# A change to a kernel

A Trainium2 kernel in raw Bass for eight cores. Each change is traced through the code before it is run; then its result is given, and at the end why.

## The inputs

From the reference program:

~~~python
kernel_name = 'mk_adj_resnorm_d2_adj_256_ad6de9'
~~~

The reference program's inputs, by name, type and shape, before any split over the cores:

~~~text
x: float32 [16, 1024, 256]
adj: float32 [16, 1024, 1024]
L0_gnn_W1: float32 [5, 256, 512]
L0_gnn_b1: float32 [5, 512]
L0_gnn_W2: float32 [5, 512, 256]
L0_gnn_b2: float32 [5, 256]
L0_gnn_fusion_w: float32 [5]
L1_gnn_w_se: float32 [3, 256]
L1_gnn_b_se: float32 [3]
L1_gnn_conv1_w: float32 [256, 256, 1]
L1_gnn_bn1_g: float32 [256]
L1_gnn_bn1_b: float32 [256]
L1_gnn_bn1_m: float32 [256]
L1_gnn_bn1_v: float32 [256]
L1_gnn_conv2_w: float32 [256, 256, 17]
L1_gnn_bn2_g: float32 [256]
L1_gnn_bn2_b: float32 [256]
L1_gnn_bn2_m: float32 [256]
L1_gnn_bn2_v: float32 [256]
L1_gnn_w_msg: float32 [256, 256]
L1_gnn_b_msg: float32 [256]
L1_gnn_w_ih: float32 [768, 512]
L1_gnn_b_ih: float32 [768]
L1_gnn_w_hh: float32 [768, 256]
L1_gnn_b_hh: float32 [768]
~~~

## The kernel

This version passes the check below. Parts that the changes do not touch are left out, as marked.

~~~python
from contextlib import ExitStack
import numpy as np
import concourse.bass as bass
from concourse import mybir
P = 128
NCORES = 8
NB, N, D = 16, 1024, 256
B = NB // NCORES
DC = D // P
NT = N // P
H2 = N // 2
DH = 512
# ... lines 13 to 37 left out
    def sem(self, name):
        return self.ctx.enter_context(self.nc.semaphore(f"{self.tag}_{name}"))
# ... lines 40 to 55 left out
def whole_program(nc, t):
    with ExitStack() as ctx:
# ... lines 58 to 67 left out
        xhi = f.xhi = x_place.sb("xhi", [P, B, DC, N], F32R)
        xlo = f.xlo = x_place.sb("xlo", [P, B, DC, N], F32R)
# ... lines 70 to 77 left out
        f.taps = region(4 * 4 * DC * 3 * D)
        taps_place = Region(nc, f.taps.end, 4 * 4 * DC * 3 * D)
# ... lines 80 to 113 left out
        hT = Region(nc, f.taps.end + 3 * 4 * DC * 3 * D, 4 * DC * 3 * D).sb("hT", [P, NG, HC, GR])
        sup2 = Region(nc, f.taps.end + 2 * 4 * DC * 3 * D, 4 * DC * 3 * D).sb("sup2", [GR, NG, D])
# ... lines 116 to 118 left out
        w1_place = Region(nc, f.taps.end + 4 * DC * 3 * D, 4 * DC * 3 * D)
# ... lines 120 to 123 left out
        mv = g.sb("mv", [P, B, NT, 2])
        mark = g.sb("mark", [P, 1])
        veps, rstd, negmean, offset = [g.sb(n, [P, B, NT]) for n in ("veps", "rstd", "negmean", "offset")]
        f.spare = region(nc.sbuf_usable_end // 32 * 32 - at[0])
        ident = f.spare.sb("ident", [P, P])
        bn = f.spare.sb("bn", [P, 2, 4, DC])
        bnp = f.spare.sb("bnp", [P, 2, DC])
        scale = f.spare.sb("scale", [P, 2, DC])
        shift = f.spare.sb("shift", [P, 2, DC])
        minus_scale = f.spare.sb("minus_scale", [P, DC])
        half = f.half = f.spare.sb("half", [P, B * NT])
        pY = [m.bank(f"pY{k}") for k in range(4)]
        pT = [m.bank(f"pT{k}") for k in range(2)]
        pH = [m.bank(f"pH{k}") for k in range(2)]
        ld = m.sem("x0T_loaded")
        gl = m.sem("group_constants_loaded")
        il = m.sem("ident_loaded")
        x_ld = [m.sem(f"x_loaded{k}") for k in range(4)]
        cl = m.sem("conv_constants_loaded")
        w1l = [m.sem(f"w1_loaded{k}") for k in range(NG)]
        w2l = [m.sem(f"w2_loaded{k}") for k in range(NG)]
        b1l = m.sem("b1_loaded")
        b2l = m.sem("b2_loaded")
        wl = m.sem("taps_loaded")
        x_st = m.sem("x1_stored")
        hset = m.sem("half_set")
        pads = m.sem("pads_zeroed")
        dve = m.sem("dve_chain")
        pw = m.sem("degree_powered")
        an = m.sem("adj_rows_normed")
        tr = m.sem("adj_transposed")
        nt = m.sem("nadjT_ready")
        wm = m.sem("fusion_max")
        we = m.sem("fusion_exp")
        gm = m.sem("group_multiplied")
        gr = m.sem("group_bank_read")
        om = m.sem("group_out_multiplied")
        orr = m.sem("group_out_read")
        ar = m.sem("group_out_weighted")
        fr_g = m.sem("group_fused")
        bst = m.sem("bn_stats_done")
        bag = m.sem("mean_var_done")
        fadd = m.sem("fused_added")
        vep = m.sem("var_eps_done")
        rst = m.sem("rstd_done")
        x1r = m.sem("x1_ready")
        xt = m.sem("x1_transposed")
        xhr = m.sem("x1T_hi_ready")
        xlr = m.sem("x1T_lo_ready")
        cw = m.sem("conv1_weights_split")
        c1 = m.sem("conv1_multiplied")
        hr = m.sem("h_ready")
        chain = m.sem("bn_chain")
        pows = m.sem("bn_powered")
        gs0 = m.sem("first_pairs_summed")
# ... lines 179 to 184 stand in the diff
        dr0 = m.sem("D_first_half_ready")
        dr = m.sem("D_ready")
        dh = m.sem("D_hi_ready")
        dl = m.sem("D_lo_ready")
        c2 = m.sem("conv2_multiplied")
        mr0 = m.sem("M_first_ready")
        sr = m.sem("sums_ready")
        yi = m.sem("y_set")
        ya = m.sem("y_added")
        yr = m.sem("y_ready")
        PS = (1, 0, 2)
        SUMS = [(c, j, 3 * a + max(0, k - 1)) for a, c in enumerate(PS) for k, j in enumerate((0, 3, 1, 2))]
        NS, ND = len(SUMS), 9
        ADDS = {0: (0,), 3: (1,), 1: (0, 1), 2: (0, 1)}
        START = {j: [(0, 0), (1, 1), (0, 3)] for j in (0, 1, 2)} | {3: [(1, 0), (0, 2), (1, 3)]}
        LAST_USE = [max(n for n, sm in enumerate(SUMS) if sm[2] == k) for k in range(ND)]
        OPS = [(n, odd, co) for n, sm in enumerate(SUMS) if n > 1 for odd in ADDS[sm[1]] for co in range(DC)]
        OPS_TO = [sum(o[0] <= n for o in OPS) for n in range(NS)]
        STREAM_AT = {LAST_USE[k - SLOTS] + 1: k for k in range(SLOTS, ND)}
        DW = PQ - 1
        PHASES = [((0,), range(4, 8)), ((1,), range(4, 8)), ((0, 1), range(1, 4)), ((0, 1), range(0, 1))]
        PHASE_TILES = [[(b, k) for b in bs for k in ks] for bs, ks in PHASES]
        TILES_TO = [sum(len(p) for p in PHASE_TILES[:n + 1]) for n in range(len(PHASES))]
        UNITS = [((0,), range(4, 8), 4), ((1,), range(4, 8), 8), ((0,), range(1, 4), 11), ((1,), range(1, 4), 14),
                 ((0, 1), range(0, 1), 16)]
        NU = len(UNITS)
        X1_STORES = 16 * sum(len(u[0]) for u in UNITS)
        def span(e):
            bs, ks, _n = UNITS[e]
            return slice(bs[0], bs[-1] + 1), slice(ks[0] * P, (ks[-1] + 1) * P)
        def part_of(bank, e):
            bs, ks, _n = UNITS[e]
            return bank[:, 0:len(bs) * len(ks) * P].rearrange("p (b w) -> p b w", b=len(bs))
        def taps(c, i):
            if c == 1:
                return pairs[:].rearrange("p c k n -> p (c k) n")[:, i::3, :]
# ... lines 221 to 227 stand in the diff
            return pY[FILLS.index((step, k)) % 4]
        def x_bank(e, ci):
            return pY[ci] if e in (2, 4) else pT[ci]
        def h_bank(e, c):
            return pY[2 + c] if e % 2 else pH[c]
        def all_groups(x):
            return x[:, :].unsqueeze(2).to_broadcast([GR, NG, GR])
        f.NS, f.ND, f.pY, f.pT, f.pH = NS, ND, pY, pT, pH
        f.taps_split, f.multiplied, f.streams, f.y_added, f.y_ready = wo, c2, dr, ya, yr
        nodes_sync, nodes_gpsimd, nodes_scalar, nodes_vector, nodes_tensor = nodes_stage(nc, t, m, f)
        with nc.Block() as block:
            @block.sync
            def _(sp):
                def load_x(e):
                    q, nh = e % 2, 1 - e // 2
                    sp.dma_start(x1[:, q, 4 * nh:4 * nh + 4, :], t["x"][q][:, 4 * nh:4 * nh + 4, :]).then_inc(x_ld[e], 16)
                sp.dma_start(x0T[:], t["l0_xT"]).then_inc(ld, 16)
                for k in range(NG):
                    sp.dma_start(w1[:, k], t["l0_w1"][:, k]).then_inc(w1l[k], 16)
                    if k == 0:
                        sp.dma_start(small[:], t["l0_small"]).then_inc(gl, 16)
                load_x(0)
                sp.dma_start(w1stage[:], t["conv1_w"]).then_inc(cl, 16)
                sp.dma_start(bn[:], t["bn"]).then_inc(cl, 16)
                for k in range(NG):
                    sp.dma_start(w2[k], t["l0_w2"][:, k]).then_inc(w2l[k], 16)
                    if k == 0:
                        sp.dma_start(b2[:], t["l0_b2"]).then_inc(b2l, 16)
                for e in range(1, 4):
                    load_x(e)
                for i in range(DC):
                    sp.dma_start(even[:, i, :, :], t["conv2_w"][:, i, 0::2, :]).then_inc(wl, 16)
                    sp.dma_start(odd[:, i, 0:TAPS // 2, :], t["conv2_w"][:, i, 1::2, :]).then_inc(wl, 16)
                nodes_early, nodes_late = nodes_sync(sp)
                nodes_early()
                for bs, ks, ready in UNITS:
                    sp.wait_ge(x1r, ready)
                    for b in bs:
                        at = slice(ks[0], ks[-1] + 1)
                        sp.dma_start(t["x1"][b][:, at, :], x1[:, b, at, :]).then_inc(x_st, 16)
                sp.wait_ge(x_st, X1_STORES)
                nodes_late()
            @block.gpsimd
            def _(pool):
                nc.gpsimd.memset(ghalf[:, :], -0.5).then_inc(hset, 1)
                nc.gpsimd.memset(half[:, :], -0.5).then_inc(hset, 1)
                nc.gpsimd.memset(odd[:, :, NPAIR - 1, :], 0.0).then_inc(pads, 1)
                nc.gpsimd.memset(h4[:, :, :, 0:PAD // 4], 0.0).then_inc(pads, 1)
                nc.gpsimd.memset(h4[:, :, :, (PAD + N) // 4:HQ], 0.0).then_inc(pads, 1)
                pool.wait_ge(hset, 2)
                def rstd_of(ph):
                    bs, ks = PHASES[ph]
                    at = (slice(None), slice(bs[0], bs[-1] + 1), slice(ks[0], ks[-1] + 1))
                    pool.wait_ge(vep, 2 * ph + 2)
                    h = half[:, 0:len(bs) * len(ks)].rearrange("p (b k) -> p b k", b=len(bs))
# ... lines 283 to 288 stand in the diff
                rstd_of(0)
                pool.wait_ge(chain, 1)
                nc.gpsimd.tensor_tensor(bnp[:].rearrange("p a c -> p (a c)"), scale[:].rearrange("p a c -> p (a c)"),
# ... lines 292 to 297 stand in the diff
            def _(act):
                def taps_high(n):
                    src, inner = tap_source(n)
                    if n == 1:
                        act.wait_ge(gs, 1)
# ... lines 303 to 310 stand in the diff
                    for b, k in PHASE_TILES[ph]:
                        nc.scalar.activation(x1[:, b, k, :], x1[:, b, k, :], ACT.Identity, scale=rstd[:, b, k:k + 1],
                                             bias=offset[:, b, k:k + 1]).then_inc(x1r, 1)
                def high_x(e):
                    bs, cols = span(e)
                    for ci in range(DC):
                        act.wait_ge(xt, DC * e + ci + 1)
                        nc.scalar.copy(xhi[:, bs, ci, cols], part_of(x_bank(e, ci), e)).then_inc(xhr, 1)
                def relu_h(e):
                    bs, cols = span(e)
                    at = slice((PAD + cols.start) // 4, (PAD + cols.stop) // 4)
                    for c in range(DC):
                        if e == 0:
                            act.wait_ge(chain, 4)
                        act.wait_ge(c1, DC * e + c + 1)
                        nc.scalar.activation(h4[:, 2 * c + bs.start:2 * c + bs.stop, :, at],
                                             part_of(h_bank(e, c), e).rearrange("p b (w r) -> p b r w", r=4), ACT.Relu,
                                             scale=scale[:, 0, c:c + 1], bias=shift[:, 0, c:c + 1]).then_inc(hr, 1)
                def await_fill(step, k):
                    act.wait_ge(gm, ACT_FILLS.index((step, k)) + 1)
                    return bank_of(step, k)
                def read_sup1(k):
                    nc.scalar.copy(sup1[:, k, :], await_fill("U", k)[0:GR, :]).then_inc(gr, 1)
                def relu_group(k):
                    bank = await_fill("H", k)
                    for e in range(HC):
                        ins = nc.scalar.activation(hT[:, k, e, :], bank[:, e * GR:(e + 1) * GR], ACT.Relu,
                                                   bias=b1[:, k, e:e + 1])
                    ins.then_inc(gr, 1)
                def read_sup2(k):
                    nc.scalar.copy(sup2[:, k, :], await_fill("S", k)[0:GR, 0:D]).then_inc(gr, 1)
                read_group = {"U": read_sup1, "H": relu_group, "S": read_sup2}
                def weight_out(k):
                    act.wait_ge(orr, k + 1)
                    if k >= 3:
                        act.wait_ge(fr_g, k - 1)
                    out = fused if k == 0 else act2[:, k % 2]
                    nc.scalar.activation(out[:, :, :], pre[:, k % 2], ACT.Relu, scale=wmem[0:GP, k:k + 1]).then_inc(ar, 1)
                def high_d(k):
                    a = k % SLOTS
                    for i in range(DC):
                        if k == 0 and i == 0:
                            act.wait_ge(dr0, 1)
                        else:
                            act.wait_ge(dr, k + 1)
                        ch = slice(2 * i, 2 * i + 2)
                        nc.scalar.copy(Dhi[:, a, ch, :, 0:DW], Dt[:, a, ch, :, 0:DW]).then_inc(dh, 1)
                def first_sums(n):
                    if n == 0:
                        act.wait_ge(x_st, X1_STORES)
                    for co in range(DC):
# ... lines 362 to 367 stand in the diff
                act.dma_start(b1[:], t["l0_b1"]).then_inc(b1l, 16)
                act.wait_ge(wm, 1)
                nc.scalar.activation(wexp[:, :], fw, ACT.Exp, bias=wmax[:, :], accum_out=wsum[:, :]).then_inc(we, 1)
                act.wait_ge(b1l, 16)
                for step, k in ACT_FILLS:
                    read_group[step](k)
                    if step == "S" and k >= 2:
                        weight_out(k - 2)
                    if (step, k) == ("U", 4):
                        act.wait_ge(cl, 32)
                        nc.scalar.copy(w1hi[:], w1stage[:]).then_inc(cw, 1)
                    if (step, k) == ("H", 0):
                        scale_x(0)
                    if (step, k) == ("H", 4):
                        scale_x(1)
                    if (step, k) == ("S", 3):
                        high_x(0)
                high_x(1)
                weight_out(3)
                weight_out(4)
                scale_x(2)
                relu_h(0)
                high_x(2)
                scale_x(3)
                high_x(3)
                relu_h(1)
                high_x(4)
                relu_h(2)
                relu_h(3)
                relu_h(4)
                high_d(0)
                taps_high(1)
                for k in range(1, SLOTS):
                    high_d(k)
                for n in range(NS):
                    if n in (1, 2):
                        first_sums(n - 1)
                    if n == NS - 2:
                        hi_rows(0, 0)
                    if 1 <= n < NS - 1:
                        taps_high(n + 1)
                    if n in STREAM_AT:
# ... lines 410 to 415 stand in the diff
                        hi_rows(0, 1)
                exps(0, 0)
                exps(0, 1)
                for k in range(2):
                    hi_msg(0, k)
                    hi_A(0, k)
                exps(0, 2)
                for k in range(2, NT // 2):
                    hi_msg(0, k)
                for n in first_gate_weights:
                    weights_high(n)
                nodes_late()
            @block.vector
            def _(v):
                (nodes_early, square_s, operands, low_msg, mask, weights_low, first_gate_weights,
                 nodes_late) = nodes_vector(v)
                links = [0]
                def link(ins):
                    links[0] += 1
                    ins.then_inc(dve, 1)
                    v.wait_ge(dve, links[0])
                def norm(ph):
                    bs, ks = PHASES[ph]
                    at = (slice(None), slice(bs[0], bs[-1] + 1), slice(ks[0], ks[-1] + 1))
                    for b, k in PHASE_TILES[ph]:
                        nc.vector.bn_stats(stats[:, b, k, :], x1[:, b, k, :]).then_inc(bst, 1)
                    v.wait_ge(bst, TILES_TO[ph])
                    nc.vector.memset(mark[:, :], 0.0)
                    for b, k in PHASE_TILES[ph]:
                        nc.vector.bn_aggr(mv[:, b, k, :], stats[:, b, k, :]).then_inc(bag, 1)
                    v.wait_ge(bag, TILES_TO[ph])
                    nc.vector.tensor_scalar(veps[at], mv[at + (1,)], EPS, None, ALU.add).then_inc(vep, 1)
                    nc.vector.tensor_scalar(negmean[at], mv[at + (0,)], -1.0, None, ALU.mult).then_inc(vep, 1)
                def bn_coefficients():
                    v.wait_ge(cl, 32)
                    nc.vector.tensor_scalar(scale[:, :, :], bn[:, :, 3, :], EPS, None, ALU.add).then_inc(chain, 1)
                    v.wait_ge(pows, 1)
                    nc.vector.tensor_tensor(scale[:, :, :], bn[:, :, 0, :], bnp[:, :, :], ALU.mult).then_inc(chain, 1)
                    v.wait_ge(chain, 2)
                    nc.vector.tensor_tensor(shift[:, :, :], bn[:, :, 2, :], scale[:, :, :], ALU.mult).then_inc(chain, 1)
                    v.wait_ge(chain, 3)
                    nc.vector.tensor_tensor(shift[:, :, :], bn[:, :, 1, :], shift[:, :, :], ALU.subtract).then_inc(chain, 1)
                    nc.vector.tensor_scalar(minus_scale[:, :], scale[:, 1, :], -1.0, None, ALU.mult).then_inc(chain, 1)
                def low_x(e):
                    bs, cols = span(e)
                    for ci in range(DC):
                        v.wait_ge(xhr, DC * e + ci + 1)
                        nc.vector.tensor_tensor(xlo[:, bs, ci, cols], part_of(x_bank(e, ci), e), xhi[:, bs, ci, cols].bitcast(F32),
                                                ALU.subtract).then_inc(xlr, 1)
                def bias_out(k):
                    v.wait_ge(om, k + 1)
                    if k >= 2:
                        v.wait_ge(ar, k - 1)
                    nc.vector.tensor_tensor(pre[:, k % 2], bank_of("O", k)[0:GP, :].rearrange("p (b d) -> p b d", b=B),
                                            b2[:, k, :].unsqueeze(1).to_broadcast([GP, B, D]), ALU.add).then_inc(orr, 1)
                def add_out(k):
                    if k == 0:
                        return
                    v.wait_ge(ar, k + 1)
                    if k > 1:
                        v.wait_ge(fr_g, k - 1)
                    nc.vector.tensor_tensor(fused[:, :, :], fused[:, :, :], act2[:, k % 2], ALU.add).then_inc(fr_g, 1)
                def sum_pairs(i):
                    nc.vector.tensor_tensor(taps(1, i), taps(0, i), taps(2, i), ALU.add).then_inc(gs, 1)
                def outer_taps(a):
                    c = PS[a]
                    if a == 0:
                        v.wait_ge(gs, 1)
                    v.wait_ge(wo, 4 * a + 1)
                    nc.vector.tensor_tensor(taps(c, 0), taps(c, 0), taps(c, 2), ALU.add).then_inc(outer_r, 1)
                def low_d(k):
                    a = k % SLOTS
                    for i in range(DC):
                        v.wait_ge(dh, DC * k + i + 1)
# ... lines 490 to 498 stand in the diff
                        v.wait_ge(mid_r, 2 * a + 1)
                    else:
                        v.wait_ge(outer_r, a + 1)
                        v.wait_ge(wo, 4 * a + 2)
                    nc.vector.tensor_tensor(taps(c, 1 if minus else 2), taps(c, 0), taps(c, 1),
                                            ALU.subtract if minus else ALU.add).then_inc(mid_r, 1)
                def taps_low(n):
                    src, inner = tap_source(n)
                    v.wait_ge(wh, n + 1)
                    if inner:
                        nc.vector.scalar_tensor_tensor(wlo[:, n % 2], src, 0.5, whi[:, n % 2].bitcast(F32),
                                                       ALU.mult, ALU.subtract).then_inc(wo, 1)
                    else:
                        nc.vector.tensor_tensor(wlo[:, n % 2], src, whi[:, n % 2].bitcast(F32), ALU.subtract).then_inc(wo, 1)
                def stream(k):
                    c, j, a = PS[k // 3], k % 3, k % SLOTS
                    to = Dt[:, a]
                    if j == 0 and c == 0:
                        nc.vector.tensor_tensor(Pt[:, :, :, :], h4[:, :, 0::2, 0:PQ], h4[:, :, 1::2, 0:PQ], ALU.subtract).then_inc(pr, 1)
                        v.wait_ge(pr, 1)
                    if j == 0 and c == 2:
                        v.wait_ge(dr, 6)
                        nc.vector.tensor_tensor(Pt[:, :, 0, :], h4[:, :, 2, 0:PQ], h4[:, :, 1, 0:PQ], ALU.subtract).then_inc(pr, 1)
                        nc.vector.tensor_tensor(Pt[:, :, 1, :], h4[:, :, 0, 1:PQ + 1], h4[:, :, 3, 0:PQ], ALU.subtract).then_inc(pr, 1)
                        v.wait_ge(pr, 3)
                    S = h4[:, :, 1::2, :] if c == 1 else Pt[:, :, :, :]
                    lo, hi = slice(0, DW), slice(1, DW + 1)
                    if k >= SLOTS:
                        v.wait_ge(c2, DC * (LAST_USE[k - SLOTS] + 1))
                    if k == 0:
                        for i in range(DC):
                            v.wait_ge(hr, DC * (NU - 1) + i + 1)
                            ch = slice(2 * i, 2 * i + 2)
                            nc.vector.tensor_tensor(to[:, ch, :, lo], S[:, ch, :, lo], S[:, ch, :, hi],
                                                    ALU.subtract).then_inc((dr0, dr)[i], 1)
                        low_d(0)
                    elif j == 0:
                        nc.vector.tensor_tensor(to[:, :, :, lo], S[:, :, :, lo], S[:, :, :, hi], ALU.subtract).then_inc(dr, 1)
                    elif j == 1:
                        nc.vector.tensor_tensor(to[:, :, 0, lo], S[:, :, 1, lo], S[:, :, 0, hi], ALU.add)
                        nc.vector.tensor_tensor(to[:, :, 1, lo], S[:, :, 0, hi], S[:, :, 1, hi], ALU.add).then_inc(dr, 1)
                    else:
                        nc.vector.tensor_tensor(to[:, :, 0, lo], S[:, :, 0, hi], S[:, :, 1, lo], ALU.subtract)
                        nc.vector.tensor_tensor(to[:, :, 1, lo], S[:, :, 1, hi], S[:, :, 0, hi], ALU.subtract).then_inc(dr, 1)
                def y_part(co, p, odd):
                    return y[:, co, :, :].rearrange("p b (w r) -> p b w r", r=4)[:, :, :, 2 * odd + p]
                def sums(n, ops=slice(None)):
                    c, j, _k = SUMS[n]
                    if n == 2:
                        v.wait_ge(mr0, 2 * DC)
                    if c == 2:
                        v.wait_ge(ya, DC)
                    to = Y0 if c == 0 else M0
                    for odd, co in [(odd, co) for odd in ADDS[j] for co in range(DC)][ops]:
                        at = OPS.index((n, odd, co))
                        v.wait_ge(c2, DC * n + co + 1)
                        if at > 1:
                            v.wait_ge(sr, at - 1)
                        minus = j == 3 or (j == 2 and odd)
                        bank = pY[2 * (n % 2) + co][:, :]
                        if c == 2:
                            view = y_part(co, 1, odd)
                            nc.vector.scalar_tensor_tensor(
                                view, bank.rearrange("p (b w) -> p b w", b=B),
                                minus_scale[:, co:co + 1] if minus else scale[:, 1, co:co + 1], view,
                                ALU.mult, ALU.add).then_inc(sr, 1)
                            continue
                        so_far = M0 if c == 0 and j in (0, 3) else to
# ... lines 567 to 573 stand in the diff
                        ins = nc.vector.scalar_tensor_tensor(
                            view, (Y0, M0)[p][:, co, odd, :].rearrange("p (b w) -> p b w", b=B), scale[:, 1, co:co + 1], view,
                            ALU.mult, ALU.add)
                    ins.then_inc(ya, 1)
# ... lines 578 to 585 stand in the diff
                    if n in (4, 5):
                        relu_y(0, n - 4)
                    if n == 9:
                        for co in range(DC):
                            relu_y(1, co)
                v.wait_ge(gl, 16)
                link(nc.vector.tensor_tensor(A[:], adj0.unsqueeze(1).to_broadcast([GR, NG, GR]), gmask, ALU.mult))
                link(nc.vector.tensor_tensor(A[:], A[:], geye, ALU.add))
                link(nc.vector.tensor_reduce(deg[:, :], A[:], axis=AX, op=ALU.add))
                link(nc.vector.tensor_scalar(deg0[:, :], deg[:, :], 0.0, None, ALU.is_equal))
                link(nc.vector.tensor_tensor(dsafe[:, :], deg[:, :], deg0[:, :], ALU.add))
                link(nc.vector.tensor_scalar(dhave[:, :], deg0[:, :], -1.0, 1.0, ALU.mult, ALU.add))
                link(nc.vector.tensor_reduce(wrec[:, :], fw, axis=AX, op=ALU.max))
                nc.vector.tensor_scalar(wmax[:, :], wrec[:, :], -1.0, None, ALU.mult).then_inc(wm, 1)
                v.wait_ge(pw, 1)
                link(nc.vector.tensor_tensor(dinv[:, :], dpow[:, :], dhave[:, :], ALU.mult))
                nc.vector.tensor_tensor(A[:], A[:], all_groups(dinv), ALU.mult).then_inc(an, 1)
                v.wait_ge(tr, 1)
                nc.vector.tensor_tensor(nadjT[:], bank_of("T", 0)[0:GR, 0:NG * GR].rearrange("p (g n) -> p g n", g=NG),
                                        all_groups(dinv), ALU.mult).then_inc(nt, 1)
                v.wait_ge(we, 1)
                link(nc.vector.reciprocal(wrec[:, :], wsum[:, :]))
                link(nc.vector.tensor_scalar(wsm[:, :], wexp[:, :], wrec[:, :], None, ALU.mult))
                link(nc.vector.tensor_tensor(wmem[:, :], wsm[:, :], member, ALU.mult))
                v.wait_ge(x_ld[0], 16)
                norm(0)
                bn_coefficients()
                v.wait_ge(cw, 1)
                nc.vector.tensor_tensor(w1lo[:], w1stage[:], w1hi[:].bitcast(F32), ALU.subtract).then_inc(cw, 1)
                v.wait_ge(b2l, 16)
                for k in range(NG):
                    bias_out(k)
                    if k:
                        add_out(k - 1)
                    if k == 0:
                        v.wait_ge(x_ld[1], 16)
                        norm(1)
                    if k == 1:
                        for e in (2, 3):
                            v.wait_ge(x_ld[e], 16)
                        norm(2)
                    if k == 2:
                        low_x(0)
                low_x(1)
                add_out(NG - 1)
                v.wait_ge(fr_g, NG - 1)
                nc.vector.tensor_tensor(x1[0:GN, :, 0, :], x1[0:GN, :, 0, :], fused[0:GN], ALU.add).then_inc(fadd, 1)
                v.wait_ge(fadd, 1)
                norm(3)
                v.wait_ge(wl, 32 * DC)
                v.wait_ge(gm, len(ACT_FILLS))
                nc.vector.tensor_tensor(taps(1, 0), taps(0, 0), taps(2, 0), ALU.add).then_inc(gs0, 1)
                low_x(2)
                low_x(3)
                v.wait_ge(gs0, 1)
                nc.vector.tensor_copy(whi[:, 0], tap_source(0)[0]).then_inc(wh, 1)
                low_x(4)
                taps_low(0)
                v.wait_ge(pads, 3)
                stream(0)
                sum_pairs(2)
                v.wait_ge(gs, 1)
                taps_low(1)
                sum_pairs(1)
                outer_taps(0)
                v.wait_ge(gs, 2)
                for k in range(1, SLOTS):
                    stream(k)
                for k in range(1, SLOTS):
                    low_d(k)
                inner_taps(0, 0)
                inner_taps(0, 1)
                for n in range(NS):
                    if n > 2:
                        sums(n - 1)
                    if n in (7, 8):
                        add_up(1, n - 7)
                    if n == NS - 2:
                        operands(0, 0)
                    if 1 <= n < NS - 1:
                        taps_low(n + 1)
                    if n == NS - 3:
# ... lines 668 to 685 stand in the diff
                        operands(0, 1)
                    if n >= NS - 2:
                        add_up(0, n - NS + 2)
                low_msg(0, 0)
                mask(0, 0)
                low_msg(0, 1)
                mask(0, 1)
                low_msg(0, 2)
                mask(0, 2)
                for k in range(3, NT // 2 + 1):
                    low_msg(0, k)
                for n in first_gate_weights:
                    weights_low(n)
                nodes_late(last_sums)
            @block.tensor
            def _(pe):
                def transposes(e):
                    bs, ks, ready = UNITS[e]
                    pe.wait_ge(x1r, ready)
                    for ci in range(DC):
                        if e == 2:
                            pe.wait_ge(orr, NG)
                        elif e:
                            pe.wait_ge(xlr, DC * max(0, e - 2) + ci + 1)
                        for at, (b, k) in enumerate((b, k) for b in bs for k in ks):
                            ins = nc.tensor.transpose(x_bank(e, ci)[:, at * P:(at + 1) * P],
                                                      x1[:, b, k, ci * P:(ci + 1) * P], ident[:, :])
                        ins.then_inc(xt, 1)
                def conv1(e):
                    bs, cols = span(e)
                    pe.wait_ge(cw, 2)
                    pe.wait_ge(xlr, DC * e + DC)
                    for c in range(DC):
                        if e == 1:
                            pe.wait_ge(orr, NG)
                        if e > 1:
                            pe.wait_ge(hr, DC * (e - 2) + c + 1)
                        cs = slice(c * P, (c + 1) * P)
                        products(nc, part_of(h_bank(e, c), e), [
                            (w1hi[:, i, cs], w1lo[:, i, cs], xhi[:, bs, i, cols], xlo[:, bs, i, cols])
                            for i in range(DC)]).then_inc(c1, 1)
                def await_read(step, k):
                    if step == "T":
                        pe.wait_ge(nt, 1)
                    elif step == "O":
                        pe.wait_ge(orr, k + 1)
                    else:
                        pe.wait_ge(gr, ACT_FILLS.index((step, k)) + 1)
                def bank_free(step, k):
                    fill = FILLS.index((step, k))
                    if fill >= 4:
                        await_read(*FILLS[fill - 4])
                def transpose_adj(k):
                    pe.wait_ge(il, 16)
                    pe.wait_ge(an, 1)
                    for k in range(NG):
# ... lines 742 to 773 left out
                def conv2(n):
                    c, j, k = SUMS[n]
                    a = k % SLOTS
                    pe.wait_ge(wo, n + 1)
                    if n in (2, 3):
                        pe.wait_ge(mr0, DC * (n - 1))
                    elif n >= 4:
                        pe.wait_ge(sr, OPS_TO[n - 2])
                    for ci in range(DC):
# ... lines 783 to 787 left out
                        for co in range(DC):
                            steps = []
                            for L in range(3):
# ... lines 791 to 794 left out
                                cs = slice(co * P, (co + 1) * P)
                                steps.append((whi[:, n % 2, 3 * ci + L, cs], wlo[:, n % 2, 3 * ci + L, cs], cols[0], cols[1]))
                            ins = products(nc, pY[2 * (n % 2) + co][:, :].rearrange("p (b w) -> p b w", b=B), steps,
# ... lines 798 to 829 left out
def nodes_stage(nc, t, m, f):
# ... lines 831 to 833 left out
    xhi, xlo, y, half = f.xhi, f.xlo, f.y, f.half
# ... lines 835 to 875 left out
    wihh = f.taps.sb("wihh", [P, XK, 3 * D], F32R)
    wihl = f.taps.sb("wihl", [P, XK, 3 * D], F32R)
# ... lines 878 to 885 left out
    wo = m.sem("n_weights_lo")
# ... lines 887 to 952 left out
    def shares(eng, ops, b, k):
# ... lines 954 to 957 left out
        ops.tensor_scalar(old[:, :], th[:, D:2 * D], 0.5, 1.5, ALU.mult, ALU.add).then_inc(old_s, 1)
        ops.tensor_scalar(new[:, :], th[:, D:2 * D], -0.5, 0.5, ALU.mult, ALU.add).then_inc(new_r, 1)
        eng.wait_ge(x1l[k % 2], 64 * b + 16 * (k // 2) + 16)
        eng.wait_ge(old_s, g + 1)
        ops.tensor_tensor(old[:, :], old[:, :], x1[:, k % 2, :], ALU.mult).then_inc(old_r, 1)
# ... lines 963 to 967 left out
    def sync(sp):
# ... lines 969 to 983 left out
        def body(b):
            gates, nxt = b > 0, b + 1 < B
            for n in range(STEPS):
# ... lines 987 to 989 left out
                elif n + 4 < STEPS:
                    load_adj(b, n + 4)
                elif nxt:
# ... lines 993 to 1007 left out
        def late():
            sp.wait_ge(wo, NM)
# ... lines 1010 to 1065 left out
    def scalar(act):
# ... lines 1067 to 1070 left out
        def bias_s(b):
# ... lines 1072 to 1074 left out
            for h in range(2):
# ... lines 1076 to 1078 left out
                nc.scalar.activation(ss[0:SR, h, :], pP[h][0:SR, :], ACT.Identity, bias=bse[:, :]).then_inc(s_r, 1)
# ... lines 1080 to 1097 left out
        def hi_A(b, n):
# ... lines 1099 to 1103 left out
            elif not first(b):
                act.wait_ge(av, STEPS * b)
            nc.scalar.copy(Ahi[:, n % 3], E[:, n % 4]).then_inc(ah_r, 1)
        def hi_c(b, h):
            act.wait_ge(f.y_ready, DC * (b + 1))
            if first(b):
                act.wait_ge(wo, NM + DC)
# ... lines 1111 to 1177 left out
    def vector(v):
        def weights_low(n):
            _s, place, hi, lo = WTS[n]
            v.wait_ge(wh, n + 1)
            nc.vector.tensor_tensor(lo, place, hi.bitcast(F32), ALU.subtract).then_inc(wo, 1)
        def operands(b, h):
# ... lines 1184 to 1186 left out
            nc.vector.tensor_scalar(vt[:, 0, :], vhi[:, :], rows[:, 0:1], rows[:, 2:3], ALU.mult, ALU.add).then_inc(vt_r, 1)
            nc.vector.tensor_scalar(vt[:, 1, :], vhi[:, :], rows[:, 3:4], rows[:, 5:6], ALU.mult, ALU.add).then_inc(vt_r, 1)
# ... lines 1189 to 1192 left out
            nc.vector.scalar_tensor_tensor(Lr[:, sl], vlo[:, :], rows[:, 1:2], vt[:, 0, :], ALU.mult, ALU.add).then_inc(lr_r, 1)
            nc.vector.scalar_tensor_tensor(Rr[:, sl], vlo[:, :], rows[:, 4:5], vt[:, 1, :], ALU.mult, ALU.add).then_inc(lr_r, 1)
            v.wait_ge(lr_r, 4 * b + 2 * h + 2)
        def square_s(b):
            for h in range(2):
# ... lines 1198 to 1200 left out
                nc.vector.tensor_tensor(ss[SQ:SQ + SR, h, :], ss[0:SR, h, :], ss[0:SR, h, :], ALU.mult).then_inc(s2_r, 1)
        def low_msg(b, k):
            if first(b) and k == 0:
                v.wait_ge(mb, 32)
            if k < NT // 2:
# ... lines 1206 to 1208 left out
                nc.vector.tensor_tensor(mt_[:, k % 2, :], pP[k % 2][:, :], bmsg[:, :], ALU.add).then_inc(mg_t, 1)
# ... lines 1210 to 1215 left out
        def mask(b, n):
            v.wait_ge(e_r, STEPS * b + n + 1)
            v.wait_ge(al[n % 4], 64 * b + 16 * (n // 4) + 16)
            nc.vector.tensor_tensor(E[:, n % 4], E[:, n % 4], adj[:, n % 4], ALU.mult).then_inc(a_r, 1)
# ... lines 1220 to 1223 left out
        def bias_rz(g_b, g_k):
# ... lines 1225 to 1228 left out
            nc.vector.tensor_tensor(rz[:, :], gate_banks(g_b, g_k)[0], gate_b[:, 0:2 * D], ALU.add).then_inc(rz_r, 1)
        def arg_n(g_b, g_k):
# ... lines 1231 to 1233 left out
            nc.vector.tensor_tensor(gn[:, 0:D], hidden, gate_b[:, 3 * D:4 * D], ALU.add).then_inc(gn_r, 1)
            v.wait_ge(gn_r, g + 1)
            v.wait_ge(th_r, g + 1)
            nc.vector.scalar_tensor_tensor(gn[:, 0:D], th[:, 0:D], 1.0, gn[:, 0:D], ALU.add, ALU.mult).then_inc(tt1, 1)
            v.wait_ge(tt1, g + 1)
            nc.vector.scalar_tensor_tensor(gn[:, 0:D], gn[:, 0:D], 0.5, gate_b[:, 2 * D:3 * D], ALU.mult, ALU.add).then_inc(tt2, 1)
            v.wait_ge(gn_m, 2 * g + 2)
            v.wait_ge(tt2, g + 1)
            nc.vector.tensor_tensor(n_arg[:, :], inputs, gn[:, 0:D], ALU.add).then_inc(na_r, 1)
        def update(g_b, g_k):
# ... lines 1244 to 1248 left out
            nc.vector.tensor_tensor(upd[:, :], new[:, :], nn[:, :], ALU.mult).then_inc(g_f, 1)
            v.wait_ge(old_r, g + 1)
            v.wait_ge(g_f, g + 1)
            nc.vector.tensor_tensor(res[:, :], upd[:, :], old[:, :], ALU.add).then_inc(g_r, 1)
# ... lines 1253 to 1258 left out
            nc.vector.tensor_scalar(veps[:, :], mv[:, 1:2], EPS, None, ALU.add).then_inc(g_v, 1)
        def norm(g_b, g_k):
# ... lines 1261 to 1264 left out
            nc.vector.tensor_scalar(outt[:, g_k % 2, :], res[:, :], mv[:, 0:1], rstd[:, :],
                                    ALU.subtract, ALU.mult).then_inc(o_r, 1)
        def body(b, last_sums):
            gates, nxt = b > 0, b + 1 < B
            for n in range(STEPS):
# ... lines 1270 to 1276 left out
                if first(b) and n == 7:
                    v.wait_ge(gb, 48)
                    nc.vector.tensor_tensor(gate_b[:, 0:2 * D], gate_b[:, 0:2 * D], gn[:, :], ALU.add).then_inc(bs, 1)
# ... lines 1280 to 1315 left out
    def tensor(pe):
        def multiply_s(b):
            if first(b):
                pe.wait_ge(wo, NM)
                pe.wait_ge(ld, 48)
            for h in range(2):
# ... lines 1322 to 1324 left out
                products(nc, pP[h][0:SR, :], [(wseh[:, c, :], wsel[:, c, :], xhi[:, b, c, sl], xlo[:, b, c, sl])
# ... lines 1326 to 1331 left out
        def multiply_msg(b, pair):
# ... lines 1333 to 1336 left out
            for k in (2 * pair, 2 * pair + 1):
                ins = products(nc, pP[pair % 2][:, k % 2 * D:(k % 2 + 1) * D], [
                    (xhi[:, b, c, k * P:(k + 1) * P], xlo[:, b, c, k * P:(k + 1) * P], wmh[:, c, :], wml[:, c, :])
# ... lines 1340 to 1362 left out
        def operands(g_b, g_k):
            h, k = divmod(g_k, NT // 2)
            cs, ns = slice(k * P, (k + 1) * P), slice(g_k * P, (g_k + 1) * P)
            return ([(xhi[:, g_b, c, ns], xlo[:, g_b, c, ns]) for c in range(DC)],
                    [(chi[:, h, c, cs], f.ylo[:, c, g_b, ns]) for c in range(DC)]
                    + [(mhi[:, h, c, cs], mlo[:, h, c, cs]) for c in range(DC)])
        def gate_rz(g_b, g_k):
# ... lines 1370 to 1373 left out
            if first(g_b) and g_k == 0:
                pe.wait_ge(wo, NW)
# ... lines 1376 to 1506 left out
~~~

## The check

Each version is built for the chip and then run in the instruction-level simulator with its race detector on. The run must end, and the outputs must be finite and agree with the reference within bounds. A version can fail by a data race, a semaphore race, a deadlock, NaN or inf, wrong values, a read of memory that it has not written, or a refusal by the build. The simulator fills memory that was never written with NaN and refuses most reads of bytes that still belong to an earlier tile. The race detector takes semaphore waits and drains, with what follows from them, as order. Queue order serves between TensorE's matmuls and transposes, except in the row-tile case below; on another engine it does not order a compute instruction's write after an earlier compute instruction's read, whatever the distance. It also counts as data races, when nothing orders them, two engines on one PSUM bank and 32-partition quadrant, reads included; two matmuls from different row tiles of one tiling mode into one bank and quadrant; and two Pool instructions in which different Q7 cores both read or both write the same 16 partitions, the cores being counted from each operand's start partition. A wait on an engine's compute instruction covers its earlier compute instructions. Most reads of SBUF or PSUM bytes last written under another tensor's name are refused, padding included.

## Change 1, to the kernel above

~~~diff
--- before.py
+++ after.py
@@ -179,6 +179,8 @@
         gs = m.sem("pairs_summed")
         outer_r = m.sem("outer_taps_summed")
         mid_r = m.sem("inner_taps_ready")
+        ts = m.sem("taps_summed_by_dma")
+        yb = m.sem("y_begun")
         wh = m.sem("tap_hi_ready")
         wo = m.sem("tap_lo_ready")
         pr = m.sem("P_ready")
@@ -221,7 +223,7 @@
             return (even, odd)[c // 2][:].rearrange("p c k n -> p (c k) n")[:, i::3, :]
         def tap_source(n):
             c, j, _k = SUMS[n]
-            return taps(c, {0: 0, 3: 2, 1: 2, 2: 1}[j]), j in (1, 2)
+            return taps(c, {0: 0, 3: 2, 1: 2 if n < 4 else 0, 2: 1}[j]), j in (1, 2)
         FILLS = [(w[0], int(w[1])) for w in "U0 U1 T0 U2 U3 U4 H0 H1 S0 H2 S1 O0 H3 S2 O1 H4 S3 O2 S4 O3 O4".split()]
         ACT_FILLS = [w for w in FILLS if w[0] in "UHS"]
         def bank_of(step, k):
@@ -283,6 +285,12 @@
                     nc.gpsimd.tensor_tensor(rstd[at], veps[at], h, ALU.pow).then_inc(rst, 1)
                     pool.wait_ge(rst, 2 * ph + 1)
                     nc.gpsimd.tensor_tensor(offset[at], negmean[at], rstd[at], ALU.mult).then_inc(rst, 1)
+                def sum_taps(a):
+                    c = PS[a]
+                    pool.wait_ge(wo, 4 * a + 1)
+                    pool.dma_start(taps(c, 0), taps(c, 1), accum_op=ALU.add).then_inc(ts, 16)
+                    pool.wait_ge(ts, 32 * a - 16)
+                    pool.dma_start(taps(c, 0), taps(c, 2), accum_op=ALU.add).then_inc(ts, 16)
                 nodes_early, nodes_late = nodes_gpsimd(pool)
                 pool.wait_ge(dve, 5)
                 nc.gpsimd.tensor_tensor(dpow[:, :], dsafe[:, :], ghalf[:, :], ALU.pow).then_inc(pw, 1)
@@ -292,6 +300,12 @@
                                         half[:, 0:2 * DC], ALU.pow).then_inc(pows, 1)
                 for ph in range(1, 4):
                     rstd_of(ph)
+                sum_taps(1)
+                for co in range(DC):
+                    for b in range(B):
+                        pool.wait_ge(yb, B * co + b + 1)
+                        pool.dma_start(y[:, co, b, :], xlo[:, b, co, :].bitcast(F32), accum_op=ALU.add).then_inc(yi, 16)
+                sum_taps(2)
                 nodes_early()
                 nodes_late()
             @block.scalar
@@ -303,8 +317,12 @@
                         act.wait_ge(wh, 1)
                     if n >= 2:
                         act.wait_ge(c2, DC * (n - 1))
-                    if inner:
-                        act.wait_ge(mid_r, n // 4 * 2 + n % 4 - 1)
+                    if inner and n < 4:
+                        act.wait_ge(mid_r, n - 1)
+                    elif inner and n % 4 == 2:
+                        act.wait_ge(ts, 32 * (n // 4))
+                    elif inner:
+                        act.wait_ge(mid_r, 2 + n // 4)
                     nc.scalar.activation(whi[:, n % 2], src, ACT.Copy, scale=0.5 if inner else 1.0).then_inc(wh, 1)
                 def scale_x(ph):
                     act.wait_ge(rst, 2 * ph + 2)
@@ -362,6 +380,11 @@
                         act.wait_ge(c2, DC * n + co + 1)
                         nc.scalar.activation(M0[:, co, n, :], pY[2 * (n % 2) + co][:, :], ACT.Copy,
                                              scale=1.0 - 2 * n).then_inc(mr0, 1)
+                def begin_y(co, b):
+                    if co == b == 0:
+                        act.wait_ge(wo, 4)
+                    nc.scalar.activation(y[:, co, b, :], xhi[:, b, co, :].bitcast(F32), ACT.Identity,
+                                         bias=shift[:, 1, co:co + 1]).then_inc(yb, 1)
                 (nodes_early, bias_s, hi_rows, exps, hi_msg, hi_A, weights_high, first_gate_weights,
                  nodes_late) = nodes_scalar(act)
                 act.dma_start(ident[:], t["ident"]).then_inc(il, 16)
@@ -410,6 +433,9 @@
                         high_d(STREAM_AT[n])
                     if n == 2:
                         nodes_early()
+                    if n in (4, 5):
+                        for b in range(B):
+                            begin_y(n - 4, b)
                     if n == NS - 3:
                         bias_s(0)
                     if n == NS - 2:
@@ -490,9 +516,10 @@
                         ch = slice(2 * i, 2 * i + 2)
                         nc.vector.tensor_tensor(Dlo[:, a, ch, :, 0:DW], Dt[:, a, ch, :, 0:DW],
                                                 Dhi[:, a, ch, :, 0:DW].bitcast(F32), ALU.subtract).then_inc(dl, 1)
-                def set_y(co, b):
-                    nc.vector.tensor_tensor(y[:, co, b, :], xhi[:, b, co, :].bitcast(F32), xlo[:, b, co, :].bitcast(F32),
-                                            ALU.add).then_inc(yi, 1)
+                def inner_difference(a):
+                    c = PS[a]
+                    v.wait_ge(ts, 32 * a)
+                    nc.vector.scalar_tensor_tensor(taps(c, 1), taps(c, 1), -2.0, taps(c, 0), ALU.mult, ALU.add).then_inc(mid_r, 1)
                 def inner_taps(a, minus):
                     c = PS[a]
                     if minus:
@@ -567,7 +594,7 @@
                         nc.vector.tensor_tensor(to[:, co, odd, :], so_far[:, co, odd, :], bank,
                                                 ALU.subtract if minus else ALU.add).then_inc(sr, 1)
                 def add_up(p, co):
-                    v.wait_ge(yi, B * co + B)
+                    v.wait_ge(yi, 16 * B * DC)
                     v.wait_ge(sr, OPS_TO[7 if p == 0 else 3])
                     for odd in range(2):
                         view = y_part(co, p, odd)
@@ -578,8 +605,7 @@
                 def relu_y(b, co):
                     v.wait_ge(ya, 2 * DC)
                     v.wait_ge(sr, OPS_TO[NS - 1])
-                    nc.vector.tensor_scalar(y[:, co, b, :], y[:, co, b, :], shift[:, 1, co:co + 1], 0.0,
-                                            ALU.add, ALU.max).then_inc(yr, 1)
+                    nc.vector.tensor_scalar(y[:, co, b, :], y[:, co, b, :], 0.0, None, ALU.max).then_inc(yr, 1)
                 def last_sums(n):
                     if n < 4:
                         sums(NS - 1, slice(n, n + 1))
@@ -668,18 +694,10 @@
                         square_s(0)
                     if n in STREAM_AT:
                         stream(STREAM_AT[n])
-                    if n in (3, 7):
-                        outer_taps((n + 1) // 4)
                     if n in STREAM_AT:
                         low_d(STREAM_AT[n])
-                    if n == 5:
-                        for co in range(DC):
-                            for b in range(B):
-                                set_y(co, b)
-                    if n in (4, 8):
-                        inner_taps(n // 4, 0)
                     if n in (5, 9):
-                        inner_taps(n // 4, 1)
+                        inner_difference(n // 4)
                     if n == 2:
                         nodes_early()
                     if n == NS - 2:
~~~

### Trace

1. The hunks, in order.
 - Semaphores `ts` and `yb` are added.
 - `tap_source` takes `taps(c, 0)` for j=1 once n >= 4.
 - Pool gains `sum_taps(a)`: two accumulating DMAs into `taps(c, 0)`.
 - Pool runs `sum_taps(1)`, four accumulating DMAs into `y`, then `sum_taps(2)`, all ahead of `nodes_early()`.
 - `taps_high` waits on `mid_r` or `ts` by case.
 - ACT gains `begin_y`, called at n=4 and 5.
 - DVE loses `set_y` and gains `inner_difference`.
 - `add_up` waits for `yi` at `16 * B * DC`.
 - `relu_y` loses its bias operand.
 - The loop loses `outer_taps`, `set_y` and `inner_taps` for a=1, 2.

2. Algebra of the taps. `SUMS` gives n=4a+k with j = 0, 3, 1, 2. The old a=1 path made t0+t2, then t0+t2+t1 in `taps(c, 2)` and t0+t2-t1 in `taps(c, 1)`. The new path adds `taps(c, 1)` and `taps(c, 2)` into `taps(c, 0)`, which gives t0+t1+t2. n=6 and n=10 (j=1) read index 0, where that sum stands. `inner_difference` computes -2*t1 + (t0+t1+t2) = t0-t1+t2 for j=2 at index 1. For n=2 the source stays index 2, still written by `inner_taps(0, 0)`. The values agree up to fp32 rounding.

3. Is `taps(c, 0)` still being read when the first DMA writes it? `pool.wait_ge(wo, 4 * a + 1)` is 5 for a=1 and 9 for a=2. Count 5 is `taps_low(4)`, the DVE reader of `taps(0, 0)`, and it waited `wh` 5, the ACT reader. The earlier pair sums on DVE read `taps(0, i)` and `taps(2, i)`, and a wait on a DVE instruction covers earlier ones. n=5 and n=9 read index 2, which the DMAs only read. The WAR is closed.

4. Order of the two accumulations. `pool.wait_ge(ts, 32 * a - 16)` is 16 for a=1, when only one DMA has been issued. For a=2 it is 48, when exactly three have been issued. Each therefore means everything has landed. The Trainium skill's DMA page warns that an accumulate beside another access of the same bytes loses updates, and asks for a wait on the earlier DMA's semaphore; this is that wait.

5. Can the third DMA's increments meet the wait for `ts` 32? That DMA needs `wo` 9, so it needs `taps_low(8)`, which needs `wh` 9 from `taps_high(8)`. ACT passed `act.wait_ge(ts, 32 * (n // 4))` in `taps_high(6)` before that. DVE passed `v.wait_ge(ts, 32 * a)` at n=5, before `taps_low(8)` at n=7. Both waits precede the third DMA. The waits for 64 need all four. No semaphore race is found.

6. `mid_r` counts. `inner_taps(0, 0)` and `(0, 1)` give 1 and 2; `inner_difference(1)` and `(2)` give 3 and 4. ACT waits n-1 = 1, 2 for n=2, 3, then 2+1=3 for n=7 and 2+2=4 for n=11. These match. `outer_r` is now raised once, and `inner_taps(0, 0)` waits for 1.

7. `inner_difference(1)` writes `taps(0, 1)`. Its DMA reader is finished by `ts` 32. Its old DVE reader `sum_pairs(1)` is covered by `v.wait_ge(gs, 2)`. ACT reads the index-0 sum at n=6 at the same time, a read beside a read. ACT reads the difference at n=7 after `mid_r` 3. For a=2, `sum_pairs` readers of `taps(2, 1)` are covered alike.

8. `begin_y`. ACT reads `xhi`, which it wrote itself. The last write, `high_x(4)`, was followed by `low_x(4)` after `xhr`, then by `conv1(4)` after `xlr`, then by `relu_h(4)` waiting on `c1`. The RAW is closed. `shift` is complete at `chain` 4, waited in `relu_h(0)`. A per-partition bias and an fp32 view are ordinary operands for ACTIVATE.

9. Where does `y` lie? Its allocation line is left out, so its former tenant is not visible. The new line `act.wait_ge(wo, 4)` covers `taps_low(3)`, the last reader of `pairs`, and ACT's own read through `wh` 4. It also covers all DVE work before it. The old first write stood at DVE n=5, about one trip later. No printed line shows a tenant alive between these points. `Y0` and `M0` are separate tensors that `add_up` reads while writing `y`.

10. The y DMAs. `pool.wait_ge(yb, B * co + b + 1)` waits for 1, 2, 3, 4; ACT raises `yb` in the same order (co=0 at n=4, co=1 at n=5). The four destinations are disjoint. `xlo` was finished by `low_x(4)`, before `taps_low(0)` on DVE, hence before `wo` 4. Source and destination are both fp32 and the DMAs are issued from Pool, where the skill's DMA page places accumulation. Rows are 1024 elements for `y` and 256 for the taps, below the 2048-element CCE limit. The partition dim leads in both patterns.

11. `yi`. Four DMAs of 16 make 64, and `add_up` waits for 16*2*2 = 64. The shared count is harmless because only the full total is waited for. `add_up(1, 0)` at n=7 then reads complete `y`. `relu_y` applies `max` with 0; the shift is already inside `y` exactly once. `relu_y` and the c=2 sums stand behind `ya`.

12. Is there a deadlock? Pool waits for `wo` 5, raised by DVE at n=3, which needs `taps_high(4)` at ACT n=3, which needs `c2` 6. None of these needs the new DMAs. ACT n=4 runs `begin_y(0, b)`. ACT n=5 waits for `ts` 32, already issued by Pool ahead of the y DMAs, then runs `begin_y(1, b)`. DVE n=5 waits for the same 32. DVE n=7 waits for `yi` 64 in `add_up`, before `taps_low(8)`; Pool's y DMAs precede `sum_taps(2)`, so they do not need `wo` 9. After that `wo` reaches 9, `ts` reaches 64, and ACT n=9 and DVE n=9 go on.

13. Pool's `nodes_early()` now runs only after `wo` 9 and `ts` 48. Would something before n=7 need it? Its body is left out. The printed node work starts with `bias_s(0)` and `square_s(0)` at n=NS-3=9 and goes on with `operands` at n=10, all after `wo` 9. ACT and DVE `nodes_early` at n=2 are left out too, so this point cannot be settled from the printed lines, and none shows a cycle.

14. Weighing. Counts, values and orders close. The riskiest new access is the accumulating write into `taps(c, 0)`, closed by `pool.wait_ge(wo, 4 * a + 1)` and `pool.wait_ge(ts, 32 * a - 16)`. What remains open is the unseen placement of `y` and the delayed Pool `nodes_early`. The forecast is that the version passes.

Verdict before the run: it passes the check (chance of passing: 77 in 100).

### Result

The version passed the check. It also gave the right result on a Trainium2 chip.

## Why change 1 passed

A near version failed with a semaphore race:

~~~text
SemaphoreRace: DVE (I-1390) waits for semaphore $167 f_y_set >= 32, which can be met by Pool (I-384) (incremented it to 16), Pool (I-386) (incremented it to 32) and also by Pool (I-388) (incremented it to 48), Pool (I-390) (incremented it to 64): on hardware the wait may pass after either.
~~~

From that version to this one:

~~~diff
--- before.py
+++ after.py
@@ -595,5 +595,5 @@
                                                 ALU.subtract if minus else ALU.add).then_inc(sr, 1)
                 def add_up(p, co):
-                    v.wait_ge(yi, 16 * (B * co + B))
+                    v.wait_ge(yi, 16 * B * DC)
                     v.wait_ge(sr, OPS_TO[7 if p == 0 else 3])
                     for odd in range(2):
~~~

The easiest place to break is `yi`. One semaphore is raised by four accumulating DMAs into `y`, 16 each. `pool.wait_ge(yb, B * co + b + 1)` orders each DMA after its `begin_y`, but nothing makes one wait for the previous DMA to land.

The near version waited `16 * (B * co + B)`, which is 32 for co=0. Its message names that wait (DVE I-1390). Pool I-384 and I-386 can meet it, and so can I-388 and I-390. Nothing orders the last two after the wait, or after the increments of the first two: ACT begins co=1 at n=5, while `add_up(1, 0)` stands at DVE n=7. The Trainium skill's DMA page states the deciding rule: engines finish independently, so a later DMA's early increments can fill the count before an earlier one has landed.

`v.wait_ge(yi, 16 * B * DC)` waits for 64, the whole total, so no subset of increments can meet it.

The shared `ts` stays sound for a different reason. `pool.wait_ge(ts, 32 * a - 16)` waits for 16 or 48, each everything issued so far. The third DMA needs `wo` 9, which comes only after both readers have passed `ts` 32. The version passed the check and gave the right result on a chip. The near version on a chip: not run.

The trace in hindsight. The forecast was right. Step 11 decided it: four DMAs of 16 make 64, and only that full total is waited for. Steps 4 and 5 did the same for `ts`, with 16, 32, 48 and 64 recounted correctly.

Step 9 rested on the left-out allocation of `y`, and its words that `Y0` and `M0` are separate tensors are not settled by a printed line either. Step 13 rested on the left-out bodies of `nodes_early`. The passing run settles both doubts for the checker: no race on the placement of `y` and no deadlock from the later Pool `nodes_early()`. The chip run gave the right result too.

To carry over. When compute writes are replaced by several DMAs that share one semaphore, check that each wait asks for the total of every DMA that can be in flight at that point, or that later DMAs are ordered after the wait or after the increments that it counts; otherwise a prefix such as 32 of 64 does not show which DMAs have landed.
